# A change to a kernel

A Trainium2 kernel in Tile for eight cores. Each change is traced through the code before it is run; then its result is given, and at the end why.

## The inputs

From the reference program:

~~~python
kernel_name = 'mk_metaformer_d1_conv_nchw256_r4_a75ec5'
_drawn_inputs = setup_float32
def setup_float32(seed: int=0):
    np.random.seed(seed)
    _w = jnp.asarray
    def _rec_inputs():
        import jax
        import jax.numpy as jnp
        _gk = jax.random.key(0)
        x = 7.22e-05 + 1 * jax.random.normal(jax.random.fold_in(_gk, 1), (8, 64, 16, 16), jnp.float32)
        return x
    x = _rec_inputs()
    def _L0_conv_setup():
        import jax, jax.numpy as jnp
        import numpy as np
        key = jax.random.key(0)
        ks = jax.random.split(key, 7)
        B, C, H, W = (8, 64, 16, 16)
        Ck, Cv, Co = (32, 32, 64)
        s = lambda fan_in: 1.0 / np.sqrt(fan_in)
        return {'x': jax.random.normal(ks[0], (B, C, H, W), dtype=jnp.float32), 'w_kq': jax.random.normal(ks[1], (Ck, C), dtype=jnp.float32) * s(C), 'b_kq': jax.random.normal(ks[2], (Ck,), dtype=jnp.float32) * s(C), 'w_v': jax.random.normal(ks[3], (Cv, C), dtype=jnp.float32) * s(C), 'b_v': jax.random.normal(ks[4], (Cv,), dtype=jnp.float32) * s(C), 'w_o': jax.random.normal(ks[5], (Co, Cv), dtype=jnp.float32) * s(Cv), 'b_o': jax.random.normal(ks[6], (Co,), dtype=jnp.float32) * s(Cv)}
    _L0_conv_all = _L0_conv_setup()
    _L0_conv_in = {k: v for k, v in _L0_conv_all.items() if k in ('w_kq', 'b_kq', 'w_v', 'b_v', 'w_o', 'b_o')}
    del _L0_conv_all
    def _L0_ffn_setup():
        import jax, jax.numpy as jnp
        import numpy as np
        N_EXPERTS = 8
        TOP_K = 2
        key = jax.random.key(0)
        ks = jax.random.split(key, 5)
        B, T, C, E, H = (8, 512, 64, 8, 682)
        scale = 1.0 / np.sqrt(C)
        return {'x': jax.random.normal(ks[0], (B, T, C), dtype=jnp.float32), 'router_w': jax.random.normal(ks[1], (E, C), dtype=jnp.float32) * scale, 'w1': jax.random.normal(ks[2], (E, H, C), dtype=jnp.float32) * scale, 'w2': jax.random.normal(ks[3], (E, C, H), dtype=jnp.float32) * (1.0 / np.sqrt(H)), 'w3': jax.random.normal(ks[4], (E, H, C), dtype=jnp.float32) * scale}
    _L0_ffn_all = _L0_ffn_setup()
    _L0_ffn_in = {k: v for k, v in _L0_ffn_all.items() if k in ('router_w', 'w1', 'w2', 'w3')}
    del _L0_ffn_all
    return {'x': x, 'L0_conv_w_kq': _L0_conv_in['w_kq'], 'L0_conv_b_kq': _L0_conv_in['b_kq'], 'L0_conv_w_v': _L0_conv_in['w_v'], 'L0_conv_b_v': _L0_conv_in['b_v'], 'L0_conv_w_o': _L0_conv_in['w_o'], 'L0_conv_b_o': _L0_conv_in['b_o'], 'L0_ffn_router_w': _L0_ffn_in['router_w'], 'L0_ffn_w1': _L0_ffn_in['w1'], 'L0_ffn_w2': _L0_ffn_in['w2'], 'L0_ffn_w3': _L0_ffn_in['w3']}
def setup_float32(seed=0):
    import zlib
    import numpy as np
    out = dict(_drawn_inputs(seed))
    spreads = {}
    factors = {'L0_conv_b_kq': 4.796}
    for name, (base, spread) in spreads.items():
        noise = np.random.default_rng([zlib.crc32(name.encode()), seed]).standard_normal(out[name].shape)
        drawn = base * np.exp(spread * noise) if base else spread * noise
        out[name] = jnp.asarray(drawn.astype(out[name].dtype))
    for name, factor in factors.items():
        out[name] = (out[name] * factor).astype(out[name].dtype)
    return out
def setup_inputs():
    return {k: jnp.asarray(v).astype(jnp.bfloat16) for k, v in setup_float32(0).items()}
~~~

## The kernel

This version passes the check below.

~~~python
from concourse import mybir
F32 = mybir.dt.float32
BF = mybir.dt.bfloat16
ACT = mybir.ActivationFunctionType
OP = mybir.AluOpType
AX = mybir.AxisListType
ENG = mybir.EngineType
NE = 8
NM = 5
MAIN = 640
REM = 42
BASE0 = 0
CORES = ("core_a", "core_b", "hbm")
def input_shard_spec():
    return {
        "x": (CORES, None, None, None),
        "L0_ffn_w1": (CORES, None, None),
        "L0_ffn_w2": (CORES, None, None),
        "L0_ffn_w3": (CORES, None, None),
    }
def kernel(tc, ins, outs):
    nc = tc.nc
    ins = {k: v[tuple(slice(None) for _ in v.shape)] for k, v in ins.items()}
    out = outs[0][:, :, :, :]
    with tc.sbuf_pool(name="sb", bufs=1) as sb:
        wall = [
            sb.tile([128, NE, 384], BF, name="w13a"),
            sb.tile([128, NE, 320], BF, name="w13b"),
            sb.tile([128, NE, 384], BF, name="w2all"),
        ]
        every = sb.tile([64, NE, 256], BF, name="every")
        with tc.collective(
            replica_groups=[list(range(8))], shared_outs=[w[:] for w in wall] + [every[:]], sems=4
        ) as cc:
            with tc.manual_schedule(engines={ENG.PE, ENG.Activation, ENG.DVE, ENG.SP, ENG.Pool}):
                _body(tc, nc, sb, ins, out, cc, wall, every)
CAP = 128
def _body(tc, nc, sb, ins, out, cc, wall, every):
    x = ins["x"].rearrange("b c h w -> (b c) (h w)")
    w1, w3, w2 = (ins["L0_ffn_" + k].rearrange("e r c -> (e r) c") for k in ("w1", "w3", "w2"))
    def bcast(k, dst, src):
        inc = cc.remote_dma_broadcast_einops(dst[:], src, remote_sem=cc.sems[k], repeat="R p f -> S p R f")
        cc.wait_inc(cc.sems[k], inc, acquire=[dst[:]])
    def T(shape, dtype, name):
        return sb.tile(shape, dtype, name=name)
    xs = T([64, 256], BF, "xs")
    wkq = T([32, 64], BF, "wkq")
    wv = T([32, 64], BF, "wv")
    wo = T([64, 32], BF, "wo")
    bkq = T([32, 1], BF, "bkq")
    bv = T([32, 1], BF, "bv")
    bo = T([1, 64], BF, "bo")
    rw = T([8, 64], BF, "rw")
    w13n = [T([128, NM * 64], BF, f"wn{s}") for s in range(2)]
    w13r = [T([64, 64], BF, f"wr{s}") for s in range(2)]
    n2 = T([64, 704], BF, "n2")
    ones2 = T([128, 256], BF, "ones2")
    nc.vector.memset(ones2[:], 1.0)
    for s in range(2):
        nc.vector.memset(w13r[s][:], 0.0)
    nc.vector.memset(n2[:, 682:704], 0.0)
    nc.sync.dma_start(out=xs[:], in_=x)
    nc.scalar.dma_start(out=wkq[:], in_=ins["L0_conv_w_kq"])
    for s, w in enumerate((w1, w3)):
        nc.sync.dma_start(out=w13n[s][:], in_=w[0:MAIN].rearrange("(p m) c -> p (m c)", p=128))
    for s, w in enumerate((w1, w3)):
        nc.sync.dma_start(out=w13r[s][0:REM, :], in_=w[MAIN:682])
    nc.sync.dma_start(out=n2[:, 0:682], in_=w2)
    nc.sync.dma_start(out=rw[:], in_=ins["L0_ffn_router_w"])
    nc.sync.dma_start(out=bo[:], in_=ins["L0_conv_b_o"].unsqueeze(0))
    ident = T([128, 128], BF, "ident")
    nc.gpsimd.affine_select(
        out=ident[:], in_=ones2[:, 0:128], pattern=[[-1, 128]], compare_op=OP.is_equal, fill=0.0, base=0, channel_multiplier=1
    )
    nc.gpsimd.dma_start(out=bkq[:], in_=ins["L0_conv_b_kq"].unsqueeze(1))
    nc.gpsimd.dma_start(out=wo[:], in_=ins["L0_conv_w_o"])
    nc.gpsimd.dma_start(out=wv[:], in_=ins["L0_conv_w_v"])
    nc.gpsimd.dma_start(out=bv[:], in_=ins["L0_conv_b_v"].unsqueeze(1))
    tri = T([128, 128], BF, "tri")
    nc.gpsimd.affine_select(
        out=tri[:], in_=ones2[:, 0:128], pattern=[[1, 128]], compare_op=OP.is_ge, fill=0.0, base=0, channel_multiplier=-1
    )
    slot = T([128, 2 * CAP], BF, "slot")
    nc.gpsimd.iota(slot[:], pattern=[[1, 2 * CAP]], base=1, channel_multiplier=0, allow_small_or_imprecise_dtypes=True)
    w2r = T([128, NE, 64], BF, "w2r")
    nc.gpsimd.memset(w2r[:], 0.0)
    nc.scalar.preload_act_table_set("natural_log_exp_and_others")
    mean64 = T([64, 32], BF, "mean64")
    nc.vector.memset(mean64[:], 1.0 / 64)
    eps6 = T([128, 1], F32, "eps6")
    nc.vector.memset(eps6[:], 1e-6)
    eps5 = T([128, 1], F32, "eps5")
    nc.vector.memset(eps5[:], 1e-5)
    ones = T([1, 128], BF, "ones")
    nc.vector.memset(ones[:], 1.0)
    rwd = T([8, 4, 64], BF, "rwd")
    nc.vector.memset(rwd[:], 0.0)
    cen = T([64, 64], BF, "cen")
    nc.vector.tensor_scalar(cen[:], ident[0:64, 0:64], -1.0 / 64, None, op0=OP.add)
    wloc = [T([128, 384], BF, "l0"), T([128, 320], BF, "l1"), T([128, 384], BF, "l2")]
    with tc.psum_pool(name="ps1", bufs=1) as ps1:
        def pa(shape, dtype=F32):
            return ps1.tile(shape, dtype, name="pa", tag="a", bufs=8)
        p_xc = pa([64, 256])
        nc.tensor.matmul(p_xc[:], lhsT=cen[:], rhs=xs[:])
        p_xc2 = pa([64, 256])
        nc.tensor.matmul(p_xc2[:], lhsT=cen[:], rhs=xs[:])
        sq = T([64, 256], BF, "sq")
        nc.scalar.activation(sq[:], p_xc[:], ACT.Square)
        xc = T([64, 256], BF, "xc")
        nc.vector.tensor_copy(xc[:], p_xc2[:])
        p_w = pa([64, 32], BF)
        nc.tensor.transpose(p_w[:, 0:32], wkq[:], ident[0:32, 0:32])
        wkqT = T([64, 32], BF, "wkqT")
        nc.vector.tensor_copy(wkqT[:], p_w[:, 0:32])
        p_var = pa([32, 256])
        nc.tensor.matmul(p_var[:], lhsT=mean64[:], rhs=sq[:])
        p_kq = pa([32, 256])
        nc.tensor.matmul(p_kq[:], lhsT=wkqT[:], rhs=xc[:])
        p_vT = pa([128, 2])
        for i in range(2):
            nc.tensor.matmul(p_vT[:, i : i + 1], lhsT=sq[:, 128 * i : 128 * i + 128], rhs=mean64[:, 0:1])
        lr = T([32, 256], F32, "lr")
        nc.scalar.activation(lr[:], p_var[:], ACT.Ln, bias=eps6[0:32, :])
        r = T([32, 256], F32, "r")
        nc.scalar.activation(r[:], lr[:], ACT.Exp, scale=-0.5)
        lrT = T([128, 2], F32, "lrT")
        nc.scalar.activation(lrT[:], p_vT[:], ACT.Ln, bias=eps6[:])
        rT = T([128, 2], F32, "rT")
        nc.scalar.activation(rT[:], lrT[:], ACT.Exp, scale=-0.5)
        bkq32 = T([32, 1], F32, "bkq32")
        nc.vector.tensor_copy(bkq32[:], bkq[:])
        p_w13 = pa([128, 704], BF)
        for s in range(2):
            o = slice(64 * s, 64 * s + 64)
            for m in range(NM):
                nc.tensor.transpose(p_w13[o, 128 * m : 128 * m + 128], w13n[s][:, 64 * m : 64 * m + 64], ident[:])
        nc.scalar.copy(wloc[0][:], p_w13[:, 0:384])
        bcast(0, wall[0], wloc[0][:])
        t0 = T([32, 256], BF, "t0")
        nc.vector.tensor_tensor(t0[:], p_kq[:], r[:], op=OP.mult)
        tb = T([32, 256], BF, "tb")
        nc.vector.tensor_scalar(tb[:], t0[:], bkq32[:], None, op0=OP.add)
        p_s = [pa([128, 256]) for _ in range(2)]
        for i in range(2):
            nc.tensor.matmul(p_s[i][:], lhsT=tb[:, 128 * i : 128 * i + 128], rhs=t0[:])
        nmx = T([128, 2], F32, "nmx")
        for i in range(2):
            nc.vector.tensor_reduce(nmx[:, i : i + 1], p_s[i][:], axis=AX.X, op=OP.max, negate=True)
        p_sm = pa([128, 256], BF)
        nc.tensor.transpose(p_sm[0:32, 0:64], wo[:], ident[0:64, 0:64])
        for i in range(2):
            nc.tensor.transpose(p_sm[:, 128 + 64 * i : 192 + 64 * i], xs[:, 128 * i : 128 * i + 128], ident[0:64, 0:64])
        woT = T([32, 64], BF, "woT")
        nc.vector.tensor_copy(woT[:], p_sm[0:32, 0:64])
        bvb = T([32, 128], BF, "bvb")
        nc.vector.tensor_copy(bvb[:], bv[:].to_broadcast([32, 128]))
        p_v = pa([128, 128])
        nc.tensor.matmul(p_v[0:64, 0:64], lhsT=wv[:], rhs=woT[:])
        wvoT = T([64, 64], BF, "wvoT")
        nc.vector.tensor_copy(wvoT[:], p_v[0:64, 0:64])
        zz = T([128, 2], F32, "zz")
        rz = T([128, 2], F32, "rz")
        et = T([128, 2, 256], BF, "et")
        eT = T([128, 2, 256], BF, "eT")
        for i in range(2):
            nc.scalar.activation(
                et[:, i, :], p_s[i][:], ACT.Exp, bias=nmx[:, i : i + 1], accum_out=zz[:, i : i + 1]
            )
        for s in range(2):
            o = slice(64 * s, 64 * s + 64)
            nc.tensor.transpose(p_w13[o, 640:704], w13r[s][:], ident[0:64, 0:64])
        nc.scalar.copy(wloc[1][:], p_w13[:, 384:704])
        bcast(1, wall[1], wloc[1][:])
        p_vv = pa([128, 2, 64])
        for i in range(2):
            nc.tensor.matmul(p_vv[:, i, :], lhsT=xc[:, 128 * i : 128 * i + 128], rhs=wvoT[:])
        nc.tensor.matmul(p_v[:, 64:128], lhsT=bvb[:], rhs=woT[:], start=True, stop=False)
        nc.tensor.matmul(p_v[:, 64:128], lhsT=ones[:], rhs=bo[:], start=False, stop=True)
        vT = T([128, 2, 64], BF, "vT")
        for i in range(2):
            nc.vector.tensor_scalar(vT[:, i, :], p_vv[:, i, :], rT[:, i : i + 1], None, op0=OP.mult)
        t32 = T([128, 2, 64], F32, "t32")
        p_eT = []
        for i in range(2):
            p = pa([128, 2, 128], BF)
            p_eT.append(p)
            for j in range(2):
                nc.tensor.transpose(p[:, j, :], et[:, i, 128 * j : 128 * j + 128], ident[:])
            nc.vector.tensor_copy(eT[:, i, :], p[:].rearrange("p a b -> p (a b)"))
            nc.vector.reciprocal(rz[:, i : i + 1], zz[:, i : i + 1])
        bb = T([128, 64], F32, "bb")
        nc.vector.tensor_copy(bb[:], p_v[:, 64:128])
        xTb = T([128, 2, 64], F32, "xTb")
        nc.vector.tensor_tensor(
            xTb[:],
            p_sm[:, 128:256].rearrange("p (a c) -> p a c", a=2),
            bb[:].unsqueeze(1).to_broadcast([128, 2, 64]),
            op=OP.add,
        )
        p_o = []
        for i in range(2):
            p = pa([128, 64])
            p_o.append(p)
            for j in range(2):
                nc.tensor.matmul(
                    p[:], lhsT=eT[:, i, 128 * j : 128 * j + 128], rhs=vT[:, j, :], start=(j == 0), stop=(j == 1)
                )
        for i in range(2):
            nc.vector.scalar_tensor_tensor(
                t32[:, i, :], p_o[i][:], rz[:, i : i + 1], xTb[:, i, :], op0=OP.mult, op1=OP.add
            )
        p_w2 = pa([128, 384], BF)
        for m in range(NM):
            nc.tensor.transpose(p_w2[:, 64 * m : 64 * m + 64], n2[:, m:MAIN:NM], ident[0:64, 0:64])
        for h in range(2):
            nc.tensor.transpose(p_w2[64 * h : 64 * h + 64, 320:384], n2[:, MAIN:704], ident[0:64, 0:64])
        td = T([128, 2, 2, 64], BF, "td")
        nc.scalar.copy(td[:, :, 0, :], t32[:])
        st = T([128, 2, 6], F32, "st")
        mv = T([128, 2, 2], F32, "mv")
        for i in range(2):
            nc.vector.bn_stats(st[:, i, :], t32[:, i, :])
        nc.vector.tensor_tensor(td[:, :, 1, :], t32[:], td[:, :, 0, :], op=OP.subtract)
        for i in range(2):
            nc.vector.bn_aggr(mv[:, i, :], st[:, i, :])
        p_rw = pa([128, 16], BF)
        rwm = T([8, 1], F32, "rwm")
        nc.vector.tensor_reduce(rwm[:], rw[:], axis=AX.X, op=OP.add)
        nc.vector.tensor_scalar(rwm[:], rwm[:], 1.0 / 64, None, op0=OP.mult)
        rwc = T([8, 64], F32, "rwc")
        nc.vector.tensor_scalar(rwc[:], rw[:], rwm[:], None, op0=OP.subtract)
        nc.vector.tensor_copy(rwd[:, 0:2, :], rwc[:].unsqueeze(1).to_broadcast([8, 2, 64]))
        nc.vector.tensor_tensor(rwd[:, 2, :], rwc[:], rwd[:, 0, :], op=OP.subtract)
        p_t = pa([128, 2, 128], BF)
        for i in range(2):
            nc.tensor.transpose(p_t[:, i, :], td[:, i, :, :], ident[:])
        for j in range(2):
            nc.tensor.transpose(p_rw[:, 8 * j : 8 * j + 8], rwd[:, 2 * j : 2 * j + 2, :], ident[0:8, 0:8])
        lr2 = T([128, 2], F32, "lr2")
        nc.scalar.activation(lr2[:], mv[:, :, 1], ACT.Ln, bias=eps5[:])
        rs = T([128, 2], F32, "rs")
        nc.scalar.activation(rs[:], lr2[:], ACT.Exp, scale=-0.5)
        nc.scalar.copy(wloc[2][:], p_w2[:])
        bcast(2, wall[2], wloc[2][:])
        nc.scalar.preload_act_table_set("silu_and_others")
        rwT = T([128, 2, 8], BF, "rwT")
        hlT = T([128, 256], BF, "hlT")
        nc.vector.tensor_copy(hlT[:], p_t[:].rearrange("p a b -> p (a b)"))
        nc.vector.tensor_copy(rwT[:], p_rw[:].rearrange("p (a b) -> p a b", a=2))
        p_l = pa([128, 2, 8])
        for i in range(2):
            for j in range(2):
                nc.tensor.matmul(
                    p_l[:, i, :], lhsT=hlT[:, 128 * i : 128 * i + 128], rhs=rwT[:, j, :], start=(j == 0), stop=(j == 1)
                )
        tn = T([128, 2, 2, 64], BF, "tn")
        for i in range(2):
            nc.vector.tensor_scalar(
                tn[:, i],
                t32[:, i, :].unsqueeze(1).to_broadcast([128, 2, 64]),
                mv[:, i, 0:1],
                rs[:, i : i + 1],
                op0=OP.subtract,
                op1=OP.mult,
            )
        top = T([128, 2, 8], F32, "top")
        for i in range(2):
            nc.vector.max(top[:, i, :], p_l[:, i, :])
        msk = T([128, 2, 8], BF, "msk")
        nc.vector.tensor_tensor(msk[:], p_l[:], top[:, :, 1:2].to_broadcast([128, 2, 8]), op=OP.is_ge)
        p_c = pa([128, 2, 8])
        nc.tensor.matmul(p_c[:, 0, :], lhsT=tri[:], rhs=msk[:, 0, :])
        nc.tensor.matmul(p_c[:, 1, :], lhsT=tri[:], rhs=msk[:, 1, :], start=True, stop=False)
        nc.tensor.matmul(p_c[:, 1, :], lhsT=ones2[:, 0:128], rhs=msk[:, 0, :], start=False, stop=True)
        p_n = pa([1, 8])
        for i in range(2):
            nc.tensor.matmul(p_n[:], lhsT=ones2[:, 0:1], rhs=msk[:, i, :], start=(i == 0), stop=(i == 1))
        d = T([128, 2, 8], F32, "d")
        for i in range(2):
            nc.vector.tensor_scalar(
                d[:, i, :], p_l[:, i, :], top[:, i, 0:1], rs[:, i : i + 1], op0=OP.subtract, op1=OP.mult
            )
        th = T([128, 2, 8], F32, "th")
        nc.scalar.activation(th[:], d[:], ACT.Tanh, scale=0.5)
        rank = T([128, 2, 8], F32, "rank")
        nc.vector.tensor_tensor(rank[:], p_c[:], msk[:], op=OP.mult)
        P = T([128, 2, NE, CAP], BF, "P")
        def onehot(e, base):
            for i in range(2):
                nc.vector.tensor_scalar(
                    P[:, i, e, :], slot[:, base : base + CAP], rank[:, i, e : e + 1], None, op0=OP.is_equal
                )
        for e in range(4):
            onehot(e, BASE0)
        den = T([128, 2, 8], F32, "den")
        nc.vector.tensor_scalar(den[:], th[:], -1.0, 1.0, op0=OP.mult, op1=OP.add)
        onehot(4, BASE0)
        nc.vector.reciprocal(den[:], den[:])
        onehot(5, BASE0)
        ee = T([128, 2, 2, 8], F32, "ee")
        nc.vector.scalar_tensor_tensor(ee[:, 0], th[:], 1.0, den[:], op0=OP.add, op1=OP.mult)
        onehot(6, BASE0)
        nc.vector.tensor_tensor(ee[:, 1], ee[:, 0], msk[:], op=OP.mult)
        onehot(7, BASE0)
        sums = T([128, 2, 2], F32, "sums")
        nc.vector.tensor_reduce(sums[:], ee[:], axis=AX.X, op=OP.add)
        cnt = T([1, 1], mybir.dt.int32, "cnt")
        nc.vector.tensor_reduce(cnt[:], p_n[:], axis=AX.X, op=OP.max)
        S = T([128, 2], F32, "S")
        nc.vector.scalar_tensor_tensor(S[:], sums[:, 0], 1e-9, sums[:, 1], op0=OP.mult, op1=OP.add)
        nc.vector.reciprocal(S[:], S[:])
        g = T([128, 2, 8], F32, "g")
        nc.vector.tensor_tensor(g[:], ee[:, 1], S[:].unsqueeze(2).to_broadcast([128, 2, 8]), op=OP.mult)
    for h in range(2):
        o = slice(64 * h, 64 * h + 64)
        nc.gpsimd.tensor_copy(w2r[o, h::2, :], wall[2][o, h::2, 320:384])
    def wcol(e, m):
        return wall[0][:, e, 128 * m : 128 * m + 128] if m < 3 else wall[1][:, e, 128 * (m - 3) : 128 * m - 256]
    units = []
    for q in range(4):
        for e in (2 * q, 2 * q + 1):
            for m in range(NM):
                units.append([(e, wcol(e, m), slice(0, 128), wall[2][:, e, 64 * m : 64 * m + 64], m)])
        units.append(
            [(e, wall[1][:, e, 256:320], slice(64 * (e % 2), 64 * (e % 2) + 64), w2r[:, e, :], NM) for e in (2 * q, 2 * q + 1)]
        )
    NG = 11
    Pg = T([128, 2, NE, CAP], BF, "Pg")
    PT = T([128, NE, 256], BF, "PT")
    X = T([128, NE, CAP], BF, "X")
    hs = T([128, 44, CAP], BF, "hs")
    hm = T([128, 44, CAP], BF, "hm")
    ys = T([128, NE, 64], BF, "ys")
    with tc.psum_pool(name="ps2", bufs=1, reuse_waits="tile") as ps2:
        def gated(eng, base, q):
            for e in (2 * q, 2 * q + 1):
                for i in range(2):
                    eng.tensor_scalar(
                        Pg[:, i, e, :], slot[:, base : base + CAP], rank[:, i, e : e + 1], g[:, i, e : e + 1],
                        op0=OP.is_equal, op1=OP.mult,
                    )
        def gather(q, copy):
            pX = ps2.tile([128, 2, CAP], F32, name="pX", tag="t", bufs=1)
            for i in range(2):
                nc.tensor.matmul(
                    pX[:], lhsT=tn[:, i], rhs=P[:, i, 2 * q : 2 * q + 2, :], start=(i == 0), stop=(i == 1)
                )
            copy(X[:, 2 * q : 2 * q + 2, :], pX[:])
        def spread(q, copy):
            pT = ps2.tile([128, 2, 2, 128], BF, name="pT", tag="t", bufs=1)
            for e in range(2):
                for i in range(2):
                    nc.tensor.transpose(pT[:, e, i, :], Pg[:, i, 2 * q + e, :], ident[:])
            copy(PT[:, 2 * q : 2 * q + 2, :], pT[:].rearrange("p a b c -> p a (b c)"))
        def hidden(k):
            p1 = ps2.tile([128, 4, CAP], F32, name="p1", tag="h1", bufs=2)
            p3 = ps2.tile([128, 4, CAP], F32, name="p3", tag="m", bufs=2)
            for a in range(4):
                for e, w, cols, w2s, m in units[4 * k + a]:
                    nc.tensor.matmul(p1[cols, a, :], lhsT=w[0:64], rhs=X[0:64, e, :])
                    nc.tensor.matmul(p3[cols, a, :], lhsT=w[64:128], rhs=X[64:128, e, :])
            u = slice(4 * k, 4 * k + 4)
            nc.scalar.activation(hs[:, u, :], p1[:], ACT.Silu)
            nc.vector.tensor_tensor(hm[:, u, :], p3[:], hs[:, u, :], op=OP.mult)
        pye = {}
        def ymm(k):
            for u in range(4 * k, 4 * k + 4):
                q, j = divmod(u, 11)
                if j == 0:
                    pye[q] = ps2.tile([128, 2, 64], F32, name="p_ye", tag="y", bufs=2)
                for e, w, cols, w2s, m in units[u]:
                    nc.tensor.matmul(
                        pye[q][:, e % 2, :], lhsT=hm[:, u, :], rhs=w2s,
                        start=(j == 0), stop=(m == NM and e % 2 == 1),
                    )
                if j == 10:
                    nc.vector.tensor_copy(ys[:, 2 * q : 2 * q + 2, :], pye[q][:])
        def overflow():
            for e in range(NE):
                onehot(e, CAP - BASE0)
            for q in range(4):
                gather(q, nc.vector.tensor_copy)
                gated(nc.vector, CAP - BASE0, q)
                spread(q, nc.vector.tensor_copy)
            for k in range(NG):
                hidden(k)
                ymm(k)
            p_f = ps2.tile([128, 2, 64], F32, name="p_f", tag="h1", bufs=2)
            for i in range(2):
                for e in range(NE):
                    nc.tensor.matmul(
                        p_f[:, i, :], lhsT=PT[:, e, 128 * i : 128 * i + 128], rhs=ys[:, e, :],
                        start=(e == 0), stop=(e == NE - 1),
                    )
            nc.vector.tensor_tensor(t32[:], t32[:], p_f[:], op=OP.add)
            nc.vector.tensor_copy(td[:, :, 0, :], t32[:])
            nc.vector.tensor_tensor(td[:, :, 1, :], t32[:], td[:, :, 0, :], op=OP.subtract)
        for q in range(4):
            gated(nc.gpsimd, BASE0, q)
        p_y = ps2.tile([64, 256], F32, name="p_y", tag="o", bufs=1)
        def combine(q):
            for e in (2 * q, 2 * q + 1):
                nc.tensor.matmul(p_y[:], lhsT=ys[:, e, :], rhs=PT[:, e, :], start=False, stop=(e == NE - 1))
        gather(0, nc.scalar.copy)
        gather(1, nc.scalar.copy)
        for k in range(NG):
            hidden(k)
            if k == 0:
                gather(2, nc.scalar.copy)
                gather(3, nc.scalar.copy)
            if k >= 1:
                ymm(k - 1)
            if k in (2, 4, 6, 8):
                spread(k // 2 - 1, nc.scalar.copy)
            if k == 3:
                for j in range(2):
                    for i in range(2):
                        nc.tensor.matmul(
                            p_y[:, 128 * i : 128 * i + 128], lhsT=td[:, i, j, :], rhs=ident[:],
                            start=(i == 0 and j == 0), stop=False,
                        )
            if k in (5, 7, 9):
                combine((k - 5) // 2)
        ymm(NG - 1)
        combine(3)
        yo = T([64, 256], BF, "yo")
        nc.vector.tensor_copy(yo[:], p_y[:])
    bcast(3, every, yo[:])
    o4 = out.rearrange("r c h w -> c r (h w)")
    for i, eng in enumerate((nc.sync, nc.scalar)):
        eng.dma_start(out=o4[32 * i : 32 * i + 32], in_=every[32 * i : 32 * i + 32, :, :])
~~~

## The check

Each version is built for the chip and then run in the instruction-level simulator with its race detector on. The run must end, and the outputs must be finite and agree with the reference within bounds. A version can fail by a data race, a semaphore race, a deadlock, NaN or inf, wrong values, a read of memory that it has not written, or a refusal by the build. The simulator fills memory that was never written with NaN and refuses most reads of bytes that still belong to an earlier tile. Tile gives a tile its slot at its first write; tiles of one tag take their slots in the order in which the code first writes them, while other ready work may be reordered; a deadlock over slots is found when the kernel is built.

## Change 1, to the kernel above

~~~diff
--- before.py
+++ after.py
@@ -93,18 +93,17 @@
     nc.vector.memset(eps5[:], 1e-5)
     ones = T([1, 128], BF, "ones")
     nc.vector.memset(ones[:], 1.0)
-    rwd = T([8, 4, 64], BF, "rwd")
-    nc.vector.memset(rwd[:], 0.0)
-    cen = T([64, 64], BF, "cen")
-    nc.vector.tensor_scalar(cen[:], ident[0:64, 0:64], -1.0 / 64, None, op0=OP.add)
+    cen = T([64, 128], BF, "cen")
+    for h in range(2):
+        nc.vector.tensor_scalar(cen[:, 64 * h : 64 * h + 64], ident[0:64, 0:64], -1.0 / 64, None, op0=OP.add)
     wloc = [T([128, 384], BF, "l0"), T([128, 320], BF, "l1"), T([128, 384], BF, "l2")]
     with tc.psum_pool(name="ps1", bufs=1) as ps1:
         def pa(shape, dtype=F32):
             return ps1.tile(shape, dtype, name="pa", tag="a", bufs=8)
         p_xc = pa([64, 256])
-        nc.tensor.matmul(p_xc[:], lhsT=cen[:], rhs=xs[:])
+        nc.tensor.matmul(p_xc[:], lhsT=cen[:, 0:64], rhs=xs[:])
         p_xc2 = pa([64, 256])
-        nc.tensor.matmul(p_xc2[:], lhsT=cen[:], rhs=xs[:])
+        nc.tensor.matmul(p_xc2[:], lhsT=cen[:, 0:64], rhs=xs[:])
         sq = T([64, 256], BF, "sq")
         nc.scalar.activation(sq[:], p_xc[:], ACT.Square)
         xc = T([64, 256], BF, "xc")
@@ -137,6 +136,12 @@
                 nc.tensor.transpose(p_w13[o, 128 * m : 128 * m + 128], w13n[s][:, 64 * m : 64 * m + 64], ident[:])
         nc.scalar.copy(wloc[0][:], p_w13[:, 0:384])
         bcast(0, wall[0], wloc[0][:])
+        p_sm = pa([128, 256], BF)
+        nc.tensor.transpose(p_sm[0:32, 0:64], wo[:], ident[0:64, 0:64])
+        for i in range(2):
+            nc.tensor.transpose(p_sm[:, 128 + 64 * i : 192 + 64 * i], xs[:, 128 * i : 128 * i + 128], ident[0:64, 0:64])
+        woT = T([32, 64], BF, "woT")
+        nc.scalar.copy(woT[:], p_sm[0:32, 0:64])
         t0 = T([32, 256], BF, "t0")
         nc.vector.tensor_tensor(t0[:], p_kq[:], r[:], op=OP.mult)
         tb = T([32, 256], BF, "tb")
@@ -144,21 +149,16 @@
         p_s = [pa([128, 256]) for _ in range(2)]
         for i in range(2):
             nc.tensor.matmul(p_s[i][:], lhsT=tb[:, 128 * i : 128 * i + 128], rhs=t0[:])
-        nmx = T([128, 2], F32, "nmx")
-        for i in range(2):
-            nc.vector.tensor_reduce(nmx[:, i : i + 1], p_s[i][:], axis=AX.X, op=OP.max, negate=True)
-        p_sm = pa([128, 256], BF)
-        nc.tensor.transpose(p_sm[0:32, 0:64], wo[:], ident[0:64, 0:64])
-        for i in range(2):
-            nc.tensor.transpose(p_sm[:, 128 + 64 * i : 192 + 64 * i], xs[:, 128 * i : 128 * i + 128], ident[0:64, 0:64])
-        woT = T([32, 64], BF, "woT")
-        nc.vector.tensor_copy(woT[:], p_sm[0:32, 0:64])
+        p_v = pa([128, 136])
+        nc.tensor.matmul(p_v[0:64, 0:64], lhsT=wv[:], rhs=woT[:])
+        wvoT = T([64, 64], BF, "wvoT")
+        nc.scalar.copy(wvoT[:], p_v[0:64, 0:64])
+        nc.tensor.transpose(p_sm[0:64, 64:72], rw[:], ident[0:8, 0:8])
         bvb = T([32, 128], BF, "bvb")
         nc.vector.tensor_copy(bvb[:], bv[:].to_broadcast([32, 128]))
-        p_v = pa([128, 128])
-        nc.tensor.matmul(p_v[0:64, 0:64], lhsT=wv[:], rhs=woT[:])
-        wvoT = T([64, 64], BF, "wvoT")
-        nc.vector.tensor_copy(wvoT[:], p_v[0:64, 0:64])
+        nmx = T([128, 2], F32, "nmx")
+        for i in range(2):
+            nc.vector.tensor_reduce(nmx[:, i : i + 1], p_s[i][:], axis=AX.X, op=OP.max, negate=True)
         zz = T([128, 2], F32, "zz")
         rz = T([128, 2], F32, "rz")
         et = T([128, 2, 256], BF, "et")
@@ -167,6 +167,8 @@
             nc.scalar.activation(
                 et[:, i, :], p_s[i][:], ACT.Exp, bias=nmx[:, i : i + 1], accum_out=zz[:, i : i + 1]
             )
+        rw0 = T([64, 8], BF, "rw0")
+        nc.vector.tensor_copy(rw0[:], p_sm[0:64, 64:72])
         for s in range(2):
             o = slice(64 * s, 64 * s + 64)
             nc.tensor.transpose(p_w13[o, 640:704], w13r[s][:], ident[0:64, 0:64])
@@ -177,6 +179,7 @@
             nc.tensor.matmul(p_vv[:, i, :], lhsT=xc[:, 128 * i : 128 * i + 128], rhs=wvoT[:])
         nc.tensor.matmul(p_v[:, 64:128], lhsT=bvb[:], rhs=woT[:], start=True, stop=False)
         nc.tensor.matmul(p_v[:, 64:128], lhsT=ones[:], rhs=bo[:], start=False, stop=True)
+        nc.tensor.matmul(p_v[:, 128:136], lhsT=cen[:], rhs=rw0[:])
         vT = T([128, 2, 64], BF, "vT")
         for i in range(2):
             nc.vector.tensor_scalar(vT[:, i, :], p_vv[:, i, :], rT[:, i : i + 1], None, op0=OP.mult)
@@ -189,6 +192,8 @@
                 nc.tensor.transpose(p[:, j, :], et[:, i, 128 * j : 128 * j + 128], ident[:])
             nc.vector.tensor_copy(eT[:, i, :], p[:].rearrange("p a b -> p (a b)"))
             nc.vector.reciprocal(rz[:, i : i + 1], zz[:, i : i + 1])
+        rwT = T([128, 2, 8], BF, "rwT")
+        nc.vector.tensor_copy(rwT[:, 0, :], p_v[:, 128:136])
         bb = T([128, 64], F32, "bb")
         nc.vector.tensor_copy(bb[:], p_v[:, 64:128])
         xTb = T([128, 2, 64], F32, "xTb")
@@ -198,6 +203,7 @@
             bb[:].unsqueeze(1).to_broadcast([128, 2, 64]),
             op=OP.add,
         )
+        nc.vector.tensor_tensor(rwT[:, 1, :], p_v[:, 128:136], rwT[:, 0, :], op=OP.subtract)
         p_o = []
         for i in range(2):
             p = pa([128, 64])
@@ -224,19 +230,9 @@
         nc.vector.tensor_tensor(td[:, :, 1, :], t32[:], td[:, :, 0, :], op=OP.subtract)
         for i in range(2):
             nc.vector.bn_aggr(mv[:, i, :], st[:, i, :])
-        p_rw = pa([128, 16], BF)
-        rwm = T([8, 1], F32, "rwm")
-        nc.vector.tensor_reduce(rwm[:], rw[:], axis=AX.X, op=OP.add)
-        nc.vector.tensor_scalar(rwm[:], rwm[:], 1.0 / 64, None, op0=OP.mult)
-        rwc = T([8, 64], F32, "rwc")
-        nc.vector.tensor_scalar(rwc[:], rw[:], rwm[:], None, op0=OP.subtract)
-        nc.vector.tensor_copy(rwd[:, 0:2, :], rwc[:].unsqueeze(1).to_broadcast([8, 2, 64]))
-        nc.vector.tensor_tensor(rwd[:, 2, :], rwc[:], rwd[:, 0, :], op=OP.subtract)
         p_t = pa([128, 2, 128], BF)
         for i in range(2):
             nc.tensor.transpose(p_t[:, i, :], td[:, i, :, :], ident[:])
-        for j in range(2):
-            nc.tensor.transpose(p_rw[:, 8 * j : 8 * j + 8], rwd[:, 2 * j : 2 * j + 2, :], ident[0:8, 0:8])
         lr2 = T([128, 2], F32, "lr2")
         nc.scalar.activation(lr2[:], mv[:, :, 1], ACT.Ln, bias=eps5[:])
         rs = T([128, 2], F32, "rs")
@@ -244,10 +240,8 @@
         nc.scalar.copy(wloc[2][:], p_w2[:])
         bcast(2, wall[2], wloc[2][:])
         nc.scalar.preload_act_table_set("silu_and_others")
-        rwT = T([128, 2, 8], BF, "rwT")
         hlT = T([128, 256], BF, "hlT")
         nc.vector.tensor_copy(hlT[:], p_t[:].rearrange("p a b -> p (a b)"))
-        nc.vector.tensor_copy(rwT[:], p_rw[:].rearrange("p (a b) -> p a b", a=2))
         p_l = pa([128, 2, 8])
         for i in range(2):
             for j in range(2):
@@ -286,23 +280,21 @@
         rank = T([128, 2, 8], F32, "rank")
         nc.vector.tensor_tensor(rank[:], p_c[:], msk[:], op=OP.mult)
         P = T([128, 2, NE, CAP], BF, "P")
-        def onehot(e, base):
+        def onehot(eng, e, base):
             for i in range(2):
-                nc.vector.tensor_scalar(
+                eng.tensor_scalar(
                     P[:, i, e, :], slot[:, base : base + CAP], rank[:, i, e : e + 1], None, op0=OP.is_equal
                 )
-        for e in range(4):
-            onehot(e, BASE0)
+        for e in range(6):
+            onehot(nc.vector, e, BASE0)
+        for e in range(6, 8):
+            onehot(nc.gpsimd, e, BASE0)
         den = T([128, 2, 8], F32, "den")
         nc.vector.tensor_scalar(den[:], th[:], -1.0, 1.0, op0=OP.mult, op1=OP.add)
-        onehot(4, BASE0)
         nc.vector.reciprocal(den[:], den[:])
-        onehot(5, BASE0)
         ee = T([128, 2, 2, 8], F32, "ee")
         nc.vector.scalar_tensor_tensor(ee[:, 0], th[:], 1.0, den[:], op0=OP.add, op1=OP.mult)
-        onehot(6, BASE0)
         nc.vector.tensor_tensor(ee[:, 1], ee[:, 0], msk[:], op=OP.mult)
-        onehot(7, BASE0)
         sums = T([128, 2, 2], F32, "sums")
         nc.vector.tensor_reduce(sums[:], ee[:], axis=AX.X, op=OP.add)
         cnt = T([1, 1], mybir.dt.int32, "cnt")
@@ -310,7 +302,7 @@
         S = T([128, 2], F32, "S")
         nc.vector.scalar_tensor_tensor(S[:], sums[:, 0], 1e-9, sums[:, 1], op0=OP.mult, op1=OP.add)
         nc.vector.reciprocal(S[:], S[:])
-        g = T([128, 2, 8], F32, "g")
+        g = T([128, 2, 8], BF, "g")
         nc.vector.tensor_tensor(g[:], ee[:, 1], S[:].unsqueeze(2).to_broadcast([128, 2, 8]), op=OP.mult)
     for h in range(2):
         o = slice(64 * h, 64 * h + 64)
@@ -326,36 +318,38 @@
             [(e, wall[1][:, e, 256:320], slice(64 * (e % 2), 64 * (e % 2) + 64), w2r[:, e, :], NM) for e in (2 * q, 2 * q + 1)]
         )
     NG = 11
-    Pg = T([128, 2, NE, CAP], BF, "Pg")
+    gs = T([128, NE], F32, "gs")
     PT = T([128, NE, 256], BF, "PT")
     X = T([128, NE, CAP], BF, "X")
     hs = T([128, 44, CAP], BF, "hs")
     hm = T([128, 44, CAP], BF, "hm")
     ys = T([128, NE, 64], BF, "ys")
+    BUFS = {"h1": 2, "m": 3, "y": 2, "o": 1}
     with tc.psum_pool(name="ps2", bufs=1, reuse_waits="tile") as ps2:
-        def gated(eng, base, q):
-            for e in (2 * q, 2 * q + 1):
-                for i in range(2):
-                    eng.tensor_scalar(
-                        Pg[:, i, e, :], slot[:, base : base + CAP], rank[:, i, e : e + 1], g[:, i, e : e + 1],
-                        op0=OP.is_equal, op1=OP.mult,
-                    )
-        def gather(q, copy):
-            pX = ps2.tile([128, 2, CAP], F32, name="pX", tag="t", bufs=1)
+        def gather(q, tag, copy):
+            pX = ps2.tile([128, 2, CAP], F32, name="pX", tag=tag, bufs=BUFS[tag])
             for i in range(2):
                 nc.tensor.matmul(
                     pX[:], lhsT=tn[:, i], rhs=P[:, i, 2 * q : 2 * q + 2, :], start=(i == 0), stop=(i == 1)
                 )
             copy(X[:, 2 * q : 2 * q + 2, :], pX[:])
         def spread(q, copy):
-            pT = ps2.tile([128, 2, 2, 128], BF, name="pT", tag="t", bufs=1)
+            pT = ps2.tile([128, 2, 2, 128], BF, name="pT", tag="m", bufs=3)
             for e in range(2):
                 for i in range(2):
-                    nc.tensor.transpose(pT[:, e, i, :], Pg[:, i, 2 * q + e, :], ident[:])
+                    nc.tensor.transpose(pT[:, e, i, :], P[:, i, 2 * q + e, :], ident[:])
             copy(PT[:, 2 * q : 2 * q + 2, :], pT[:].rearrange("p a b c -> p a (b c)"))
+        def slot_gates():
+            pg = ps2.tile([128, NE], F32, name="pg", tag="m", bufs=3)
+            for e in range(NE):
+                for i in range(2):
+                    nc.tensor.matmul(
+                        pg[:, e : e + 1], lhsT=P[:, i, e, :], rhs=g[:, i, e : e + 1], start=(i == 0), stop=(i == 1)
+                    )
+            nc.scalar.copy(gs[:], pg[:])
         def hidden(k):
             p1 = ps2.tile([128, 4, CAP], F32, name="p1", tag="h1", bufs=2)
-            p3 = ps2.tile([128, 4, CAP], F32, name="p3", tag="m", bufs=2)
+            p3 = ps2.tile([128, 4, CAP], F32, name="p3", tag="m", bufs=3)
             for a in range(4):
                 for e, w, cols, w2s, m in units[4 * k + a]:
                     nc.tensor.matmul(p1[cols, a, :], lhsT=w[0:64], rhs=X[0:64, e, :])
@@ -375,13 +369,14 @@
                         start=(j == 0), stop=(m == NM and e % 2 == 1),
                     )
                 if j == 10:
-                    nc.vector.tensor_copy(ys[:, 2 * q : 2 * q + 2, :], pye[q][:])
+                    for e in (2 * q, 2 * q + 1):
+                        nc.scalar.mul(ys[:, e, :], pye[q][:, e % 2, :], gs[:, e : e + 1])
         def overflow():
             for e in range(NE):
-                onehot(e, CAP - BASE0)
+                onehot(nc.vector, e, CAP - BASE0)
+            slot_gates()
             for q in range(4):
-                gather(q, nc.vector.tensor_copy)
-                gated(nc.vector, CAP - BASE0, q)
+                gather(q, "m", nc.vector.tensor_copy)
                 spread(q, nc.vector.tensor_copy)
             for k in range(NG):
                 hidden(k)
@@ -396,34 +391,37 @@
             nc.vector.tensor_tensor(t32[:], t32[:], p_f[:], op=OP.add)
             nc.vector.tensor_copy(td[:, :, 0, :], t32[:])
             nc.vector.tensor_tensor(td[:, :, 1, :], t32[:], td[:, :, 0, :], op=OP.subtract)
-        for q in range(4):
-            gated(nc.gpsimd, BASE0, q)
-        p_y = ps2.tile([64, 256], F32, name="p_y", tag="o", bufs=1)
         def combine(q):
             for e in (2 * q, 2 * q + 1):
-                nc.tensor.matmul(p_y[:], lhsT=ys[:, e, :], rhs=PT[:, e, :], start=False, stop=(e == NE - 1))
-        gather(0, nc.scalar.copy)
-        gather(1, nc.scalar.copy)
+                nc.tensor.matmul(p_y[0][:], lhsT=ys[:, e, :], rhs=PT[:, e, :], start=False, stop=(e == NE - 1))
+        p_y = [None]
+        for q, tag in enumerate(("y", "y", "o", "h1")[0:2]):
+            gather(q, tag, nc.scalar.copy)
         for k in range(NG):
             hidden(k)
             if k == 0:
-                gather(2, nc.scalar.copy)
-                gather(3, nc.scalar.copy)
-            if k >= 1:
-                ymm(k - 1)
+                gather(2, "o", nc.scalar.copy)
+                gather(3, "y", nc.scalar.copy)
+            if k == 1:
+                slot_gates()
+            if k >= 2:
+                ymm(k - 2)
             if k in (2, 4, 6, 8):
                 spread(k // 2 - 1, nc.scalar.copy)
             if k == 3:
+                p_y[0] = ps2.tile([64, 256], F32, name="p_y", tag="o", bufs=1)
                 for j in range(2):
                     for i in range(2):
                         nc.tensor.matmul(
-                            p_y[:, 128 * i : 128 * i + 128], lhsT=td[:, i, j, :], rhs=ident[:],
+                            p_y[0][:, 128 * i : 128 * i + 128], lhsT=td[:, i, j, :], rhs=ident[:],
                             start=(i == 0 and j == 0), stop=False,
                         )
             if k in (5, 7, 9):
                 combine((k - 5) // 2)
+        ymm(NG - 2)
         ymm(NG - 1)
         combine(3)
+        p_y = p_y[0]
         yo = T([64, 256], BF, "yo")
         nc.vector.tensor_copy(yo[:], p_y[:])
     bcast(3, every, yo[:])
~~~

### Trace

1. The diff, in order.
 - `cen` grows to [64, 128], filled in two halves; `rwd` and its memset go. `p_xc` and `p_xc2` now use `cen[:, 0:64]`.
 - `p_sm`, `woT`, `p_v` (now [128, 136]) and `wvoT` move earlier; two copies move from Vector to Scalar. A transpose of `rw` goes to `p_sm[0:64, 64:72]`.
 - `rw0` is copied from `p_sm`; a matmul writes `p_v[:, 128:136]`; `rwT` is filled in two halves. `p_rw`, `rwm`, `rwc` go.
 - `onehot` takes an engine; experts 6 and 7 go to gpsimd. `g` becomes BF.
 - `Pg`, `gated` and tag "t" go; `gs` and `slot_gates` come; tag "m" has 3 bufs; gathers use "y" and "o".
 - `ymm` scales by `gs` on Scalar, and runs at `k - 2` instead of `k - 1`. `p_y` is created at k == 3. A tail `ymm(NG - 2)` is added.

2. `cen`. Each half is `ident[0:64, 0:64]` plus -1/64, so the values are 63/64 and -1/64, both exact in bf16. Both halves are written before the first matmul. The product `cen.T @ rw0` has 128 rows, the centred router twice, as the old duplicated `rwd[:, 0:2, :]` gave after its transpose.

3. Does `rwT` have a writer for all bytes before `p_l` reads it? `rwT[:, 0, :]` is the rounded `p_v[:, 128:136]`; `rwT[:, 1, :]` is `p_v` minus that, written after `xTb`. Both cover 128 partitions and 8 columns. The old low part had zeros in rows 64 to 127 (`rwd[:, 3]`); now those rows hold the residue too, which adds the product low times low. That is a tiny and more exact term. The subtract has one PSUM input and one SBUF input, which Vector may take. Closed.

4. `p_v` and its bank. 136 fp32 is 544 bytes, within 2 KiB. Columns 64:128 end their group with `stop=True` before the matmul into 128:136 starts a new one. The Trainium skill's PSUM page says `first_mm` clears bits over the bank and leaves data, so the finished columns 0:128 keep their values.

5. `p_sm[0:64, 64:72]`: bf16 output, start byte 128, eight elements in a run, so the pairs are aligned words. Its source `rw` is [8, 64] with an [8, 8] identity, giving [64, 8]. `rw0` copies exactly that region. `woT` was read by Scalar from the same bank; Tile orders a same-tile, same-bank pair of engines. Does moving copies onto Scalar form a cycle? `wvoT` on Scalar waits for `p_v` on PE, behind `p_s`, which waits for `tb` on Vector, which waits for `r`, issued earlier on Scalar. Every wait points back in code order.

6. Slots of tag "a", eight. First writes run p_xc, p_xc2, p_w, p_var, p_kq, p_vT, p_w13, p_sm (8), p_s0 (9), p_s1, p_v (11), p_vv, two p_eT (13, 14), two p_o (15, 16), p_w2, p_t, p_l, p_c, p_n. Tile 9 can use p_xc's slot after Square; 11 p_w's after `wkqT`; 14 p_vT's after `lrT`; 15 p_w13's after `wloc[1]`; 16 p_sm's after `xTb`; 19 p_v's after the second `rwT` write. Each release stands above its taker in the code.

7. `onehot` on gpsimd reads `slot` and `rank` and writes `P`, all SBUF, so no PSUM operand reaches that engine. `P` for q = 3 is read by `gather(3, ...)`, a tracked dependency.

8. `slot_gates`. For each e, two matmuls put sum over tokens of P times g into `pg[:, e]`, 128 slots by one column. Groups are consecutive and complete before the next `start`, so cleared bits cost nothing. `g` in bf16 rounds as the former BF `Pg` did. `gs` is written in loop k = 1, ahead of its first reader in `ymm(2)`. The Scalar multiply takes PSUM in, SBUF out, and a [128, 1] scale, which the Trainium skill's ScalarE page allows as a pointer operand.

9. Banks in `ps2`: h1 2, m 3, y 2, o 1, total 8; the former sum was t 1, h1 2, m 2, y 2, o 1, also 8. Tag "y": gathers 0, 1, 3, then `p_ye` for q = 0 at ymm(0), q = 1 at ymm(2) (u = 11), q = 2 at ymm(5), q = 3 at ymm(8). The slot for q = 2 is freed by q = 0's multiplies at u = 10, in ymm(2). Tag "o": gather 2 at k = 0, then `p_y` at k = 3. No taker precedes its release.

10. `p_y[0]` is set at k = 3, and the first `combine` is at k = 5, so the name is bound. The rebinding `p_y = p_y[0]` stands after `combine(3)`.

11. Does each `combine(q)` still find `ys` written? `ys` for pair q is written in `ymm` at `j == 10`, u = 11q + 10, which lies in ymm(u // 4), now issued in loop u // 4 + 2.
 - q = 0: u = 10, ymm(2), loop 4; `combine(0)` at loop 5.
 - q = 1: u = 21, ymm(5), loop 7; `combine(1)` at loop 7, after `ymm(k - 2)` in the body.
 - q = 2: u = 32, ymm(8), loop 10; `combine(2)` at loop 9.
 - q = 3: u = 43, ymm(10), in the tail, before `combine(3)`.

12. Follow q = 2. In loop 9 the body runs `hidden(9)`, `ymm(7)` (units 28 to 31, j = 6 to 9), then `combine((9 - 5) // 2)`. It takes `lhsT=ys[:, e, :]` for e = 4 and 5. No earlier line writes those columns: `ys` has no memset, and `overflow`, its other route to `ymm`, is never called. With the former `ymm(k - 1)`, loop 9 ran ymm(8) first, so the order held. Tile derives dependencies from code order, so the later multiplies wait for this read rather than precede it. PE therefore reads 128 partitions of `ys` bytes 512 to 767 never written.

13. `PT` for q = 2 was written by `spread(2)` in loop 6, so only the `ys` operand lacks its writer. The unwritten bytes hold NaN in the simulator.

14. Weighing. Steps 2 to 10 close. Step 12 is certain on every schedule, since it follows from code order alone. The first event is the read of `ys[:, 4, :]` before any write. Forecast: failure as a read of unwritten memory, with NaN in the output as the next likeliest label.

Verdict before the run: it reads memory that it has not written, or goes out of bounds (chance of passing: 3 in 100).

### Result

The version read memory that it had not written, or went out of bounds.

~~~text
concourse.bass_interp.WorkerFailure: Worker process crashed during simulation: 1 (exit code 1), 2 (exit code 1), 3 (exit code 1), 4 (exit code 1), 5 (exit code 1), 6 (exit code 1), 7 (exit code 1), 8 (exit code 1)
Worker 1 raised RuntimeError: Attempt to read data for sbuf tensor ys_375 (id: 84) accessed memory that's uninitialized
(The other workers' errors are in this exception's `raised`, and on stderr.)
~~~

## Trying a fix

Steps 11 and 12 found it: `ys_375` is the tile `ys`, and worker 1's message fits `combine(2)` in loop 9 reading experts 4 and 5 before `ymm(8)` in loop 10. That combine has to follow `ymm(8)`; moving it keeps the intended lag of two.

~~~diff
--- before.py
+++ after.py
@@ -417,5 +417,5 @@
                             start=(i == 0 and j == 0), stop=False,
                         )
-            if k in (5, 7, 9):
+            if k in (5, 7, 10):
                 combine((k - 5) // 2)
         ymm(NG - 2)
~~~

In loop 10 `ymm(8)` writes `ys` for experts 4 and 5 at u = 32, and `(10 - 5) // 2` is still 2, so `combine(2)` reads written bytes. `combine(0)`, `combine(1)` and `combine(3)` keep their writers ahead. No tile or bank is added. The remaining risk is a fault hidden by the crash, in the bf16 gates, the router product or the new tag order; none shows in the code. Chance of passing: 91 in 100.

The patched version passed the check.

The run confirms that loop 10 writes `ys` for experts 4 and 5 in `ymm(8)` before `combine(2)` reads them; the patched version was not run on a chip. The patch cures the fault. It gives up having `combine(2)` in loop 9, ahead of `hidden(10)`, and keeps the rest of the change. `combine(2)` could also stand after the loop, between `ymm(NG - 2)` and `ymm(NG - 1)`.

## Why change 1 failed

The deciding rule comes from the code and the message: a read placed before its only write in program order finds unwritten bytes. Before the change, `ymm(k - 1)` protected these lines, since loop 9 issued `ymm(8)` ahead of `combine(2)`. On a chip (not run) the matmul would multiply whatever those SBUF bytes hold into `p_y`, so nothing would make the result right there either.

The trace in hindsight. The forecast was right. Steps 11 and 12 decided it by tabulating the loop of each `ys` write against the loop of each `combine`; the message confirms the tensor. The patched version, differing only in the loop of `combine(2)`, settles the doubts over `p_sm`, `rwT`, `slot_gates` and the slots of tags "a", "y" and "o" for the simulator only.

To carry over. When a producer call in an unrolled software pipeline is moved to a later trip, recompute for every consumer, the last in the loop included, the trip in which its buffer is written against the trip that reads it.
